# A change to a kernel

A Trainium2 kernel in raw Bass. Each change is traced through the code before it is run; then its result is given, and at the end why.

## The inputs

The reference program's inputs, by name, type and shape:

~~~text
L0_attn_x: float32 [2, 2048, 256]
L0_attn_Wq_w: float32 [256, 256]
L0_attn_Wq_b: float32 [256]
L0_attn_Wk_w: float32 [256, 256]
L0_attn_Wk_b: float32 [256]
L0_attn_Wv_w: float32 [256, 256]
L0_attn_Wv_b: float32 [256]
L0_attn_convq_w: float32 [256, 256, 3]
L0_attn_convq_b: float32 [256]
L0_attn_convk_w: float32 [256, 256, 3]
L0_attn_convk_b: float32 [256]
L0_attn_qproj_w: float32 [256, 512]
L0_attn_qproj_b: float32 [256]
L0_attn_kproj_w: float32 [256, 512]
L0_attn_kproj_b: float32 [256]
L0_attn_tau1_w: float32 [512, 1, 3]
L0_attn_tau1_b: float32 [512]
L0_attn_tau2_w: float32 [16, 512, 1]
L0_attn_tau2_b: float32 [16]
L0_attn_del1_w: float32 [512, 1, 3]
L0_attn_del1_b: float32 [512]
L0_attn_del2_w: float32 [16, 512, 1]
L0_attn_del2_b: float32 [16]
L0_attn_out_w: float32 [256, 256]
L0_attn_out_b: float32 [256]
L0_ffn_weight: float32 [256, 256]
L0_ffn_bias: float32 [256]
L0_ffn_delta_w: float32 [256, 8]
L0_ffn_delta_act: float32 [1]
~~~

## The kernel

This version passes the check below. Parts that the changes do not touch are left out, as marked.

~~~python
from contextlib import ExitStack
import concourse.bass as bass
from concourse import mybir
F32 = mybir.dt.float32
I32 = mybir.dt.int32
F32R = mybir.dt.float32r
BF16 = mybir.dt.bfloat16
ALU = mybir.AluOpType
ACT = mybir.ActivationFunctionType
AX = mybir.AxisListType
P = 128
NB, L, D = 2, 2048, 256
H, DK = 16, 16
CT = D // P
TAPS = 3
LP = L + TAPS - 1
CH = 512
NQ = L // CH
NCHUNK = NB * NQ
TT = CH // P
HG = 4
NG = NB * H // HG
NIT = NG * NQ
KT = L // P
HALF = P // 2
HH = HG // 2
K_PARTS = (0, 0, 1)
Q_PARTS = (0, 1, 0)
TERMS = len(K_PARTS)
ROW_AUG = TERMS * DK
ROW_MAX = ROW_AUG + 2
K_S = ROW_MAX
K_ST = ROW_MAX + 2
VW = DK + 1
ZW = 64
BLOCK = 32
NBLK = D // BLOCK
EPS = 1e-5
TINY = 1e-30
LN2 = 0.6931471805599453
EXPONENT = 0x7F800000
THREE = ((0, 0), (0, 1), (1, 0))
GROUP_DMAS = 2 * (2 * TERMS + 1)
def chain(eng, sem, base=0):
    count = [0]
    def link(instruction):
        count[0] += 1
        instruction.then_inc(sem, 1)
        eng.wait_ge(sem, base + count[0])
    link.count = count
    return link
def high(eng, part, x):
    return eng.tensor_copy(part, x)
def low(eng, part, x, high_part):
    return eng.tensor_tensor(part, x, high_part.bitcast(F32), ALU.subtract)
# ... lines 56 to 74 left out
def layer_kernel(nc, t, out):
    dram = lambda name, shape, dt: nc.dram_tensor(name, shape, dt, kind="Internal").ap()
# ... lines 77 to 83 left out
    with ExitStack() as top:
        def sb(ctx, name, shape, dt=F32):
            return ctx.enter_context(nc.sbuf_tensor(name, shape, dt))
        def sem(name):
            return top.enter_context(nc.semaphore(name))
        ps = top.enter_context(nc.psum_tensor("ps", [P, 8, CH], F32))
# ... lines 90 to 114 left out
        UNITS = HH * TT * NQ
        LEAD = 12
        DEFER = 3
        W_AT, FT_AT = (22, 0), (25, UNITS // 2)
        O_AT = {(27 + n, 8 * a + 5): ("o", n, a) for n in range(2) for a in range(TT)}
# ... lines 120 to 132 left out
        PER = UNITS + 1
        SLOTS = 2 * KT
# ... lines 135 to 140 left out
        nm_max, nm_high, pad_zero, rows_set = sem("nm_max"), sem("nm_high"), sem("pad_zero"), sem("rows_set")
        ROWS_INC = 16 * HG
        mx = sb(top, "mx", [P, 2, 2, HH, TT, NQ])
        s_full, s_free = sem("s_full"), sem("s_free")
        nm_ready, group_loaded = sem("nm_ready"), sem("group_loaded")
        def rows_of(half, count):
            return slice(HALF * half, HALF * half + count)
        def place_of(j, u):
            if j == 0:
                return u % (HH * TT) // HH, u % HH, u // (HH * TT)
            return u // (HH * NQ), u // NQ % HH, u % NQ
        def s_unit(pe, s):
            j, u = items[s]
            if s >= 2:
                pe.wait_ge(s_free, s - 1)
            g, lo = j // NQ, j % NQ * CH
            qt, jh, kc = place_of(j, u)
            if j == 0 and (qt, jh) == (0, 0):
                pe.wait_ge(group_loaded, 16 * GROUP_DMAS * (kc + 1))
            if u == 0 and j % NQ == 0 and j > 0:
                pe.wait_ge(group_loaded, loads_of(g + 1))
            for half in range(2):
                r = rows_of(half, K_S)
                last = nc.tensor.matmul(ps[:, s_bank(s) + half, :], q_set[r, g % 2, jh, lo + qt * P:lo + (qt + 1) * P],
                                        k_set[r, g % 2, jh, kc * CH:(kc + 1) * CH], start=True, stop=True)
            last.then_inc(s_full, 1)
        def max_unit(dve, s):
            j, u = items[s]
            dve.wait_ge(s_full, s + 1)
            qt, jh, kc = place_of(j, u)
            b0 = s_bank(s)
            nc.vector.tensor_reduce(mx[:, j % 2, :, jh, qt, kc], ps[:, b0:b0 + 2, :], AX.X, ALU.max).then_inc(s_free, 1)
        def rows_turn(pe, s):
            j, u = items[s]
            pe.wait_ge(s_free, s - 1)
            pe.wait_ge(nm_ready, j + 1)
            nc.tensor.transpose(ps[:, s_bank(s), 0:P], nm_pad[:].bitcast(F32), ident_f[:]).then_inc(s_full, 1)
        def rows_copy(dve, s):
            j, u = items[s]
            dve.wait_ge(s_full, s + 1)
            if j > 0:
                dve.wait_ge(rows_set, j * ROWS_INC)
            nc.vector.tensor_copy(nm_rows[:], ps[0:2 * HG * TT, s_bank(s), 0:P]).then_inc(s_free, 1)
        def row_maxima(dve, s):
            j, u = items[s]
            dve.wait_ge(s_free, s + 1)
            if j > 0:
                dve.wait_ge(nm_ready, j)
            nc.vector.tensor_reduce(nm[:], mx[:, j % 2].rearrange("p a j q c -> p (a j q) c"), AX.X, ALU.max, negate=True).then_inc(nm_max, 1)
        def split_max(pool, j):
            pool.wait_ge(nm_max, j + 1)
            if j > 0:
                pool.wait_ge(s_full, rows_at[j - 1] + 1)
            cols = nm[:].rearrange("p (h q) -> p h q", h=HG)
            high(nc.gpsimd, nm_parts[:, :, 0], cols).then_inc(nm_high, 1)
            pool.wait_ge(nm_high, j + 1)
            low(nc.gpsimd, nm_parts[:, :, 1], cols, nm_parts[:, :, 0]).then_inc(nm_ready, 1)
        def rows_store(sp, j):
            sp.wait_ge(s_free, rows_at[j] + 1)
            g, lo = j // NQ, j % NQ * CH
            for h in range(HG):
                row = HALF * (h // HH) + ROW_MAX
                sp.dma_start(q_set[row:row + 2, g % 2, h % HH, lo:lo + CH].bitcast(F32).rearrange("t (a l) -> t a l", a=TT),
                             nm_rows[h * 2 * TT:(h + 1) * 2 * TT, :].bitcast(F32)).then_inc(rows_set, 16)
        early = top.enter_context(ExitStack())
        q_sp = sb(early, "q_sp", [P, CT, 2, CH], F32R)
        k_sp = sb(early, "k_sp", [P, CT, 2, CH], F32R)
        td = sb(early, "td", [48, CH])
        d_sp = sb(early, "d_sp", [48, 2, CH], F32R)
        x_c = sb(early, "x_c", [P, 2, CT, CH + TAPS - 1])
        x_p = sb(early, "x_p", [P, 2, 2, CT, CH + TAPS - 1], F32R)
        m_p = sb(early, "m_p", [P, 2, 2, CT, TAPS, D], F32R)
        wv_t = sb(early, "wv_t", [P, CT, D])
        wv_p = sb(early, "wv_p", [P, 2, CT, D], F32R)
        side_bias = sb(early, "side_bias", [P, 2, CT, 3])
        dw_w = sb(early, "dw_w", [P, 2, CT, 2, TAPS])
        dw_b = sb(early, "dw_b", [P, 2, CT, 2])
        pw_w = sb(early, "pw_w", [P, 2, CT * 2, H])
        pw_b = sb(early, "pw_b", [48, 1])
        w_in = sb(early, "w_in", [P, 2, CT, D])
        biases = sb(early, "biases", [P, 3, 2, CT])
        da = sb(early, "da", [P, 1])
        hid = sb(early, "hid", [P, 2, CT, 2, CH])
        qx = sb(early, "qx", [P, CT, CH])
        tau_r = sb(early, "tau_r", [P, CT, CH])
        b_in, b_conv, b_proj = (biases[:, k] for k in range(3))
        v_flat = v_all[:].rearrange("p n h w -> p (n h w)")
        W_CONV, W_PROJ = 2 * CT * TAPS * D, 2 * 2 * CT * D
        conv = v_flat[:, 0:W_CONV].rearrange("p (s m t c) -> p s m t c", s=2, m=CT, t=TAPS)
        proj = v_flat[:, W_CONV:W_CONV + W_PROJ].rearrange("p (s m o) -> p s m o", s=2, m=2 * CT)
        d_t = v_flat[:, W_CONV + W_PROJ:2 * W_CONV + W_PROJ].rearrange("p (s c t o) -> p s c t o", s=2, c=CT, t=TAPS)
        x_loaded = [sem(f"x_loaded{p}") for p in range(2)]
        x_high, x_ready = sem("x_high"), sem("x_ready")
        wv_loaded, wv_high, dw_loaded = sem("wv_loaded"), sem("wv_high"), sem("dw_loaded")
        wv_ready = sem("wv_ready")
        w_loaded = [sem(f"w_loaded{s}") for s in "qk"]
        w_in_loaded = sem("w_in_loaded")
        d_full, d_out = sem("d_full"), sem("d_out")
        m_full, m_out = sem("m_full"), sem("m_out")
        beta_full, bias_set, fd_tanh = sem("beta_full"), sem("bias_set"), sem("fd_tanh")
        fd_loaded, ones_set = sem("fd_loaded"), sem("ones_set")
        mid_ready, tap_done, conv_done, gelu_done = sem("mid_ready"), sem("tap_done"), sem("conv_done"), sem("gelu_done")
        td_full, td_ready = sem("td_full"), sem("td_ready")
        d_high, d_split = sem("d_high"), sem("d_split")
        k_full, k_high, k_split = sem("k_full"), sem("k_high"), sem("k_split")
        q_full, q_evac, q_high, q_split = sem("q_full"), sem("q_evac"), sem("q_high"), sem("q_split")
        v_full, v_evac = sem("v_full"), sem("v_evac")
        k_stored, q_stored = sem("k_stored"), sem("q_stored")
        d_stored, tau_stored, tau_loaded = sem("d_stored"), sem("tau_stored"), sem("tau_loaded")
        N_DW = 8
        v_bank = lambda n, v: 5 if (n, v) == (0, 1) else 2
        TD_BANK = 3
        COMBOS = [(k, c, r) for c in range(CT) for r in range(2) for k in range(2)]
        ONE_EACH = lambda *places: [int(p in places) for p in range(15)]
        PRE_STEP = {2: ONE_EACH(6, 9, 10, 13, 14)} | {n: ONE_EACH(5, 6, 9, 10, 13, 14) for n in range(3, 7)} | {7: [1] * 13 + [0, 0]}
        DVE_PLACES = ((0, 1, 2), (3, 4, 5), (6,), (7, 8, 9), (10,), (11, 12, 13), (14,))
        pre_at, PRE = {}, 0
        for n, counts in PRE_STEP.items():
            for place, count in enumerate(counts):
                pre_at[n, place] = range(PRE, PRE + count)
                PRE += count
        def edges(n):
            q = n % NQ
            cols = [(0, slice(1 if q == 0 else 0, CH - 1 if q == NQ - 1 else CH))]
            if q == 0:
                cols.append((1, slice(0, 1)))
            if q == NQ - 1:
                cols.append((2, slice(CH - 1, CH)))
            return cols
        def x_load(eng, n):
            b, lo = n // NQ, n % NQ * CH
            eng.dma_start(x_c[:, n % 2], t["x_t"][:, :, b, lo:lo + CH + TAPS - 1].rearrange("c p l -> p c l")).then_inc(x_loaded[n % 2], 16)
        with nc.Block() as block:
            @block.sync
            def _(sp):
                def store_parts(dst, src, n, o, done):
                    b, lo = n // NQ, n % NQ * CH
                    sp.dma_start(dst[:, b, 2 * HG * o:2 * HG * (o + 1), :, lo:lo + CH].rearrange("t h d l -> (h d) t l"),
                                 src[:, o].bitcast(F32)).then_inc(done, 16)
                for s in (1, 0):
                    side = "qk"[s]
                    sp.dma_start(proj[:, s, CT:], t[f"proj{side}"].rearrange("(a p) o -> p a o", p=P)[:, CT:]).then_inc(w_loaded[s], 16)
                    sp.dma_start(conv[:, s], t[f"conv{side}"].rearrange("(a p) t c -> p a t c", p=P)).then_inc(w_loaded[s], 16)
                    sp.dma_start(proj[:, s, :CT], t[f"proj{side}"].rearrange("(a p) o -> p a o", p=P)[:, :CT]).then_inc(w_in_loaded, 16)
                    sp.dma_start(w_in[:, s], t[f"w{side}"].rearrange("(a p) i -> p a i", p=P)).then_inc(w_in_loaded, 16)
                sp.dma_start(biases[:], t["biases"]).then_inc(w_in_loaded, 16)
                x_load(sp, 0)
                sp.dma_start(wv_t[:], t["wv"].rearrange("(a p) o -> p a o", p=P)).then_inc(wv_loaded, 16)
                sp.dma_start(bv_bc[:], t["bv"].partition_broadcast(P)).then_inc(wv_loaded, 16)
                x_load(sp, 1)
                for n in range(NCHUNK):
                    b, lo = n // NQ, n % NQ * CH
                    if n + 2 < NCHUNK:
                        sp.wait_ge(conv_done, 8 * n + 8)
                        sp.wait_ge(x_ready, n + 1)
                        x_load(sp, n + 2)
                    sp.wait_ge(td_ready, n + 1)
                    sp.dma_start(tau_rows[b, :, lo:lo + CH], td[0:H, :]).then_inc(tau_stored, 16)
                    sp.wait_ge(tau_stored, 16 * (n + 1))
                    if n > 0:
                        sp.wait_ge(q_evac, CT * n)
                    for o in range(CT):
                        src = tau_rows[b, 2 * HG * o:2 * HG * (o + 1), lo:lo + CH].unsqueeze(1).broadcast_to([2 * HG, DK, CH])
                        sp.dma_start(tau_r[:, o], src).then_inc(tau_loaded, 16)
                    if 0 < n <= NQ:
                        sp.wait_ge(k_stored, 16 * CT * n)
                        sp.wait_ge(q_stored, 16 * CT * n)
                        sp.wait_ge(d_stored, 16 * n)
                        if n > 1:
                            sp.wait_ge(group_loaded, 16 * GROUP_DMAS * (n - 1))
                        group_load(sp, 0, group_loaded, slice((n - 1) * CH, n * CH))
                    for o in range(CT):
                        sp.wait_ge(k_split, CT * n + o + 1)
                        store_parts(k_parts, k_sp, n, o, k_stored)
                    if n == NCHUNK - 1:
                        rows_store(sp, 0)
                    sp.wait_ge(d_split, n + 1)
                    sp.dma_start(delta_parts[:, b, :, lo:lo + CH].rearrange("t h l -> h t l"), d_sp[32:32 + H].bitcast(F32)).then_inc(d_stored, 16)
                    for o in range(CT):
                        sp.wait_ge(q_split, CT * n + o + 1)
                        store_parts(q_parts, q_sp, n, o, q_stored)
            @block.gpsimd
            def _(pool):
                nc.gpsimd.memset(ident_f[:], 0.0).then_inc(ident_ready, 1)
                nc.gpsimd.memset(eps_col[:], EPS).then_inc(ident_ready, 1)
                nc.gpsimd.memset(nm_pad[:].bitcast(F32), 0.0).then_inc(pad_zero, 1)
                pool.wait_ge(ident_ready, 2)
                nc.gpsimd.affine_select(out=ident_f[:], in_=ident_f[:], compare_op=ALU.not_equal, fill=1.0, base=0,
                                        pattern=[[-1, P]], channel_multiplier=1).then_inc(ident_ready, 1)
                def split_low(n):
                    pool.wait_ge(x_high, n + 1)
                    low(nc.gpsimd, x_p[:, n % 2, 1], x_c[:, n % 2], x_p[:, n % 2, 0]).then_inc(x_ready, 1)
                    pool.wait_ge(x_ready, n + 1)
                for n, ones in enumerate((k_set[:].bitcast(F32), q_set[:].bitcast(F32), v_all[:, :, :, DK:VW])):
                    if n == 2:
                        split_low(0)
                        pool.wait_ge(beta_full, 2)
                    nc.gpsimd.memset(ones, 1.0).then_inc(ones_set, 1)
                    pool.wait_ge(ones_set, n + 1)
                pool.wait_ge(pad_zero, 1)
                for n in range(NCHUNK):
                    if n + 1 < NCHUNK:
                        split_low(n + 1)
                    pool.wait_ge(d_high, n + 1)
                    low(nc.gpsimd, d_sp[32:32 + H, 1], td[32:32 + H], d_sp[32:32 + H, 0]).then_inc(d_split, 1)
                    pool.wait_ge(d_split, n + 1)
                    if n == NCHUNK - 2:
                        split_max(pool, 0)
                    for o in range(CT):
                        pool.wait_ge(q_high, CT * n + o + 1)
                        low(nc.gpsimd, q_sp[:, o, 1], qx[:, o], q_sp[:, o, 0]).then_inc(q_split, 1)
                        pool.wait_ge(q_split, CT * n + o + 1)
            @block.scalar
            def _(act):
                act.dma_start(fd[:], t["ffn_dw"].rearrange("(a p) k -> p a k", p=P)).then_inc(fd_loaded, 16)
                act.dma_start(da[:], t["ffn_da"].partition_broadcast(P)).then_inc(fd_loaded, 16)
                for k, name in enumerate(("tau", "del")):
                    act.dma_start(dw_w[:, k], t[f"{name}1w"].rearrange("(a p) r t -> p a r t", p=P)).then_inc(dw_loaded, 16)
                    act.dma_start(dw_b[:, k], t[f"{name}1b"].rearrange("(a p) r -> p a r", p=P)).then_inc(dw_loaded, 16)
                    act.dma_start(pw_w[:, k], t[f"{name}2w"].rearrange("p (j h) -> p j h", h=H)).then_inc(dw_loaded, 16)
                    act.dma_start(pw_b[32 * k:32 * k + H, :], t[f"{name}2b"].unsqueeze(1)).then_inc(dw_loaded, 16)
                act.wait_ge(fd_loaded, 32)
                nc.scalar.activation(fd[:], fd[:], ACT.Tanh, scale=4.0).then_inc(fd_tanh, 1)
                nc.scalar.activation(da[:], da[:], ACT.Tanh, scale=4.0).then_inc(fd_tanh, 1)
                act.wait_ge(fd_tanh, 2)
                nc.scalar.activation(fd[:], fd[:], ACT.Exp, scale=0.5 * LN2).then_inc(fd_exp, 1)
                nc.scalar.activation(act_factor[:], da[:], ACT.Exp, scale=0.5 * LN2).then_inc(fd_exp, 1)
                def split_high(n):
                    act.wait_ge(x_loaded[n % 2], 16 * (n // 2 + 1))
                    if n >= 2:
                        act.wait_ge(q_full, CT * (n - 1))
                    nc.scalar.activation(x_p[:, n % 2, 0], x_c[:, n % 2], ACT.Copy).then_inc(x_high, 1)
                def middle(n, js):
                    act.wait_ge(x_loaded[n % 2], 16 * (n // 2 + 1))
                    for j in js:
                        k, c, r = COMBOS[j]
                        nc.scalar.activation(hid[:, k, c, r], x_c[:, n % 2, c, 1:1 + CH],
                                             ACT.Identity, bias=dw_b[:, k, c, r:r + 1], scale=dw_w[:, k, c, r, 1:2]).then_inc(mid_ready, 1)
                def gelu(n):
                    for j, (k, c, r) in enumerate(COMBOS):
                        act.wait_ge(conv_done, 8 * n + j + 1)
                        nc.scalar.activation(hid[:, k, c, r], hid[:, k, c, r], ACT.Gelu).then_inc(gelu_done, 1)
                def k_highs(n, o):
                    act.wait_ge(k_full, CT * n + o + 1)
                    if n > 0:
                        act.wait_ge(k_stored, 16 * CT * n)
                    for which, cols in edges(n):
                        last = nc.scalar.activation(k_sp[:, o, 0, cols], ps[:, o, cols], ACT.Identity, bias=side_bias[:, 1, o, which:which + 1])
                    last.then_inc(k_high, 1)
                act.wait_ge(dw_loaded, 16 * N_DW)
                split_high(0)
                middle(0, range(8))
                gelu(0)
                act.wait_ge(bias_set, 1)
                for o in range(CT):
                    k_highs(0, o)
                for n in range(NCHUNK):
                    act.wait_ge(td_full, n + 1)
                    if n > 0:
                        act.wait_ge(tau_stored, 16 * n)
                        act.wait_ge(d_split, n)
                    nc.scalar.activation(td[0:H, :], ps[0:H, TD_BANK, :], ACT.Sigmoid, bias=pw_b[0:H, :])
                    nc.scalar.activation(td[32:32 + H, :], ps[32:32 + H, TD_BANK, :], ACT.Sigmoid, bias=pw_b[32:32 + H, :]).then_inc(td_ready, 1)
                    if n + 1 < NCHUNK:
                        middle(n + 1, range(4))
                    if n > 0:
                        k_highs(n, 0)
                    if n + 1 < NCHUNK:
                        middle(n + 1, range(4, 8))
                    if n > 0:
                        k_highs(n, 1)
                    act.wait_ge(td_ready, n + 1)
                    if n > 0:
                        act.wait_ge(d_stored, 16 * n)
                    nc.scalar.activation(d_sp[32:32 + H, 0], td[32:32 + H, :], ACT.Copy).then_inc(d_high, 1)
                    if n + 1 < NCHUNK:
                        split_high(n + 1)
                        gelu(n + 1)
                    for o in range(CT):
                        act.wait_ge(q_evac, CT * n + o + 1)
                        if n > 0:
                            act.wait_ge(q_stored, 16 * CT * n)
                        nc.scalar.activation(q_sp[:, o, 0], qx[:, o], ACT.Copy).then_inc(q_high, 1)
                nc.scalar.activation(warm_exp[:], eps_col[:], ACT.Exp)
            @block.vector
            def _(dve):
                def tap(n, which, js):
                    for j in js:
                        k, c, r = COMBOS[j]
                        y_ = hid[:, k, c, r]
                        dve.wait_ge(mid_ready if which == 0 else tap_done, 8 * n + j + 1)
                        nc.vector.scalar_tensor_tensor(y_, x_c[:, n % 2, c, which:which + CH], dw_w[:, k, c, r, which:which + 1], y_, ALU.mult, ALU.add
                                                       ).then_inc(tap_done if which == 0 else conv_done, 1)
                def k_lows(n, o):
                    dve.wait_ge(k_high, CT * n + o + 1)
                    for which, cols in edges(n):
                        last = nc.vector.scalar_tensor_tensor(k_sp[:, o, 1, cols], ps[:, o, cols], side_bias[:, 1, o, which:which + 1],
                                                              k_sp[:, o, 0, cols].bitcast(F32), ALU.add, ALU.subtract)
                    last.then_inc(k_split, 1)
                def v_bias(n, v):
                    dve.wait_ge(v_full, 2 * n + v + 1)
                    if n == 0:
                        dve.wait_ge(ones_set, 3)
                    nc.vector.tensor_tensor(
                        v_all[:, n * TT + 2 * v:n * TT + 2 * v + 2, :, 0:DK], ps[:, v_bank(n, v), :].rearrange("p (a h d) -> p a h d", a=2, h=H),
                        bv_bc[:].rearrange("p (h d) -> p h d", h=H).unsqueeze(1).broadcast_to([P, 2, H, DK]), ALU.add).then_inc(v_evac, 1)
                def q_scale(n, o):
                    dve.wait_ge(q_full, CT * n + o + 1)
                    dve.wait_ge(tau_loaded, 32 * (n + 1))
                    if n > 0:
                        dve.wait_ge(q_split, CT * n)
                    for which, cols in edges(n):
                        last = nc.vector.scalar_tensor_tensor(qx[:, o, cols], ps[:, o, cols], side_bias[:, 0, o, which:which + 1],
                                                              tau_r[:, o, cols], ALU.add, ALU.mult)
                    last.then_inc(q_evac, 1)
                def m_split(s, order):
                    for t_ in range(TAPS):
                        n = TAPS * order + t_
                        dve.wait_ge(m_full, n + 1)
                        src, parts = ps[:, 3 * order + t_, :].rearrange("p (c o) -> p c o", c=CT), [m_p[:, k, s, :, t_, :] for k in range(2)]
                        if s == 0:
                            high(nc.vector, parts[0], src).then_inc(m_out, 1)
                            dve.wait_ge(m_out, 2 * n + 1)
                            low(nc.vector, parts[1], src, parts[0]).then_inc(m_out, 1)
                        else:
                            nc.vector.tensor_scalar(parts[0], src, DK ** -0.5, None, ALU.mult).then_inc(m_out, 1)
                            dve.wait_ge(m_out, 2 * n + 1)
                            nc.vector.scalar_tensor_tensor(parts[1], src, DK ** -0.5, parts[0].bitcast(F32), ALU.mult, ALU.subtract).then_inc(m_out, 1)
                link = chain(dve, dve_chain)
                def side_bias_of(s, order):
                    dve.wait_ge(beta_full, order + 1)
                    beta = ps[:, 6 + order, 0:CT * 3].rearrange("p (g k) -> p g k", k=3)
                    bias = side_bias[:, s]
                    link(nc.vector.tensor_reduce(bias[:, :, 0], beta, AX.X, ALU.add))
                    link(nc.vector.tensor_tensor(bias[:, :, 0], bias[:, :, 0], b_proj[:, s], ALU.add))
                    for k in (1, 2):
                        last = nc.vector.tensor_tensor(bias[:, :, k], bias[:, :, 0], beta[:, :, 2 * k - 2], ALU.subtract)
                        if s == 1 or k == 1:
                            link(last)
                    if s == 1:
                        last = nc.vector.tensor_scalar(bias, bias, DK ** -0.5, None, ALU.mult)
                    last.then_inc(bias_set, 1)
                    dve.wait_ge(bias_set, order + 1)
                dve.wait_ge(w_in_loaded, 16 * 5)
                for order, s in enumerate((1, 0)):
                    for t_ in range(TAPS):
                        dve.wait_ge(d_full, TAPS * order + t_ + 1)
                        for c in range(CT):
                            src = ps[:, 3 * order + t_, D * c:D * (c + 1)]
                            if t_ == 1:
                                nc.vector.tensor_tensor(d_t[:, s, c, t_, :], src, proj[:, s, c, :], ALU.add).then_inc(d_out, 1)
                            else:
                                nc.vector.tensor_copy(d_t[:, s, c, t_, :], src).then_inc(d_out, 1)
                m_split(1, 0)
                dve.wait_ge(wv_loaded, 32)
                high(nc.vector, wv_p[:, 0], wv_t[:]).then_inc(wv_high, 1)
                dve.wait_ge(wv_high, 1)
                low(nc.vector, wv_p[:, 1], wv_t[:], wv_p[:, 0]).then_inc(wv_ready, 1)
                dve.wait_ge(dw_loaded, 16 * N_DW)
                tap(0, 0, range(8))
                m_split(0, 1)
                side_bias_of(1, 0)
                tap(0, 2, range(8))
                for o in range(CT):
                    k_lows(0, o)
                def pre_max(n, place):
                    for s in (s for p in DVE_PLACES[place] for s in pre_at.get((n, p), ())):
                        j, u = items[s]
                        if u == "rows":
                            rows_copy(dve, s)
                            continue
                        max_unit(dve, s)
                        if u == UNITS - 1:
                            row_maxima(dve, s)
                for n in range(NCHUNK):
                    more = n + 1 < NCHUNK
                    if more:
                        tap(n + 1, 0, range(4))
                    pre_max(n, 0)
                    if n > 0:
                        k_lows(n, 0)
                    if more:
                        tap(n + 1, 0, range(4, 8))
                    pre_max(n, 1)
                    if n > 0:
                        k_lows(n, 1)
                        v_bias(n, 0)
                    else:
                        side_bias_of(0, 1)
                        v_bias(n, 0)
                    pre_max(n, 2)
                    if more:
                        tap(n + 1, 2, range(4))
                    pre_max(n, 3)
                    v_bias(n, 1)
                    pre_max(n, 4)
                    if more:
                        tap(n + 1, 2, range(4, 8))
                    q_scale(n, 0)
                    pre_max(n, 5)
                    q_scale(n, 1)
                    pre_max(n, 6)
            @block.tensor
            def _(pe):
                half = lambda n: ps[:, n // 2, (n % 2) * D:(n % 2 + 1) * D]
                for order, s in enumerate((1, 0)):
                    pe.wait_ge(w_loaded[s], 32)
                    for t_ in range(TAPS):
# ... lines 549 to 562 left out
                def beta(s, order):
                    for o in range(CT):
                        cols = slice(P * o, P * (o + 1))
                        for k in range(TAPS):
                            group = [(d_t[:, s, c, k, cols], b_in[:, s, c:c + 1]) for c in range(CT)]
                            if k == 1:
                                group += [(proj[:, s, CT + m, cols], b_conv[:, s, m:m + 1]) for m in range(CT)]
                            for n, (w, v) in enumerate(group):
                                last = nc.tensor.matmul(ps[:, 6 + order, o * 3 + k:o * 3 + k + 1], w, v, start=(n == 0), stop=(n == len(group) - 1))
                    last.then_inc(beta_full, 1)
                def project(n, side, o, done, place):
                    terms = [(c, tap, k) for c in range(CT) for tap in range(TAPS) for k in THREE]
                    for m, (c, tap, (kw, kx_)) in enumerate(terms):
                        mm = nc.tensor.matmul(ps[:, o, :], m_p[:, kw, side, c, tap, P * o:P * (o + 1)], x_p[:, n % 2, kx_, c, tap:tap + CH],
                                              start=(m == 0), stop=(m == len(terms) - 1))
                        if m == len(terms) - 1:
                            mm.then_inc(done, 1)
                        if m % 6 == 5:
                            pre_scores(n, place + m // 6)
                def values(n, v):
                    if n > 0:
                        pe.wait_ge(v_evac, 2 * n + v)
                    for a in range(2):
                        terms = [(c, k) for c in range(CT) for k in THREE]
                        lo = 1 + (2 * v + a) * P
                        for m, (c, (kx_, kw)) in enumerate(terms):
                            last = nc.tensor.matmul(ps[:, v_bank(n, v), D * a:D * (a + 1)], x_p[:, n % 2, kx_, c, lo:lo + P],
                                                    wv_p[:, kw, c, :], start=(m == 0), stop=(m == len(terms) - 1))
                    last.then_inc(v_full, 1)
                def pointwise(n):
                    if n > 0:
                        pe.wait_ge(td_ready, n)
                    for j, (k, c, r) in enumerate(COMBOS):
                        pe.wait_ge(gelu_done, 8 * n + j + 1)
                        last = nc.tensor.matmul(ps[32 * k:32 * k + H, TD_BANK, :], pw_w[:, k, 2 * c + r, :], hid[:, k, c, r, :],
                                                start=(j < 2), stop=(j >= 6))
                    last.then_inc(td_full, 1)
                def pre_scores(n, place):
                    for s in pre_at.get((n, place), ()):
                        if items[s][1] == "rows":
                            rows_turn(pe, s)
                        else:
                            s_unit(pe, s)
# ... lines 606 to 647 left out
        CD = TT * D
# ... lines 649 to 654 left out
        A_INC = 16 * (HG + CT)
        Z_SETS = ((0, NQ), (NQ, NQ + 2), (NQ + 2, NQ + 3), (NQ + 3, NCHUNK))
        z_set_of = lambda n: next(k for k, (lo, hi) in enumerate(Z_SETS) if lo <= n < hi)
        def z_load(sp, k):
            for n in range(*Z_SETS[k]):
                sp.dma_start(z[:, n], z_rows[n].rearrange("g h (s e) -> (g h s) e", e=ZW)).then_inc(z_loaded[k], 16)
        def z_reciprocal(dve, k):
            lo, hi = Z_SETS[k]
            dve.wait_ge(z_loaded[k], 16 * (hi - lo))
            nc.vector.reciprocal(rz[:, lo:hi], z[:, lo:hi]).then_inc(z_ready, 1)
        def z_store(sp, k):
            sp.wait_ge(z_ready, k + 1)
            for n in range(*Z_SETS[k]):
                sp.dma_start(rz_rows[n].rearrange("g h (s e) -> (g h s) e", e=ZW), rz[:, n]).then_inc(z_stored[k], 16)
        def chunk_load(sp, n):
            p, k = n % 2, z_set_of(n)
            sp.dma_start(x_in[:, p], t["x"][n * CH:(n + 1) * CH, :].rearrange("(a p) d -> p a d", p=P)).then_inc(x_in_loaded[p], 16)
            for g in range(HG):
                i = n // NQ * (HG * NQ) + g * NQ + n % NQ
                half = slice(64 * (g % 2), 64 * (g % 2) + 64)
                src = att[i].rearrange("(h r) q -> h r q", h=HG)[:, 0:DK, :]
                sp.dma_start(a_t[p][half, g // 2, :], src).then_inc(a_loaded[p], 16)
            sp.wait_ge(z_stored[k], 16 * (Z_SETS[k][1] - Z_SETS[k][0]))
            for c in range(CT):
                src = rz_rows[n, 2 * c:2 * (c + 1)].rearrange("g h q -> (g h) q").unsqueeze(1).broadcast_to([2 * HG, DK, CH])
                sp.dma_start(r_t[p][:, c, :], src).then_inc(a_loaded[p], 16)
        with ExitStack() as s3:
# ... lines 682 to 688 left out
            EARLY = 4
# ... lines 690 to 712 left out
            AHEAD = 2
            E_BUFS = 4
            ST_BUFS = 3
# ... lines 716 to 727 left out
            TILES = KT * HG
            Z_AT = NIT // NB
            LAST = (NIT - 1) * KT
            PROJECT_AT = {x0 + a: (n, a) for n, x0 in ((2, LAST - 2), (3, LAST + 2), (4, LAST + 11)) for a in range(TT)}
            ROOT_AT = {LAST - 1: (0, 1), LAST + 5: (2,), LAST + 9: (3,)}
            PVW = CH // 2
            st_bank = lambda n: 1 + n % ST_BUFS
            with nc.Block() as block:
                @block.tensor
                def _(pe):
                    def block_of(dst, p, a):
                        nc.tensor.matmul(dst, ones3[:], bias3[:, 0, 0, :], start=True, stop=False)
                        nc.tensor.matmul(dst, ident_f[:], x_in[:, p, a, :], start=False, stop=False)
                        for c in range(CT):
                            last = nc.tensor.matmul(dst, a_t[p][:, c, P * a:P * (a + 1)], wo_t[:, c, :], start=False, stop=(c == CT - 1))
                        return last
                    def loaded(n):
                        pe.wait_ge(x_in_loaded[n % 2], 16 * (n // 2 + 1))
                        pe.wait_ge(a_norm, n + 1)
# ... lines 747 to 769 left out
                    def st(x, jh):
                        i, kt = x // KT, x % KT
                        g, lo = i // NQ, i % NQ * CH
                        if kt == 0 and jh == 0:
                            pe.wait_ge(rows_set, ROWS_INC * (i + 1))
                        for half in range(2):
                            n = HG * x + HH * jh + half
                            if n >= ST_BUFS:
                                pe.wait_ge(e_ready, n - ST_BUFS + 1)
                            r = rows_of(half, K_ST)
                            nc.tensor.matmul(ps[:, st_bank(n), :], k_set[r, g % 2, jh, kt * P:(kt + 1) * P],
                                             q_set[r, g % 2, jh, lo:lo + CH], start=True, stop=True).then_inc(st_full, 1)
# ... lines 782 to 795 left out
                    def project(n, a):
                        if a == 0:
                            loaded(n)
                            if n < EARLY:
                                pe.wait_ge(s_free, len(items))
                            else:
                                pe.wait_ge(y_ready, 3 if n == EARLY else n)
                        last = block_of(tok(o_bank(n), a), n % 2, a)
                        if a % 2:
                            last.then_inc(o_full, 1)
                    def transposed(n):
                        pe.wait_ge(xq_ready, n + 1)
                        if n >= 2:
                            pe.wait_ge(t_evac, 2 * n - 2)
                        else:
                            pe.wait_ge(y_ready, EARLY)
                        dst = ps[:, t_bank(n), :].bitcast(BF16)
                        for a in range(TT):
                            for c in range(CT):
                                col = (a * CT + c) * P
                                last = nc.tensor.transpose(dst[:, col:col + P], xq_of[n % 4][:, a, P * c:P * (c + 1)], ident_b[:])
                        last.then_inc(t_full, 1)
# ... lines 818 to 867 left out
                    def root_of(k, n):
                        act.wait_ge(mean[k], n + 1)
                        nc.scalar.activation(std[:, k, n % 2], mv[:, k, n % 2, :, 1], ACT.Sqrt, bias=eps_col[:]).then_inc(root[k], 1)
                    def norm(k, n, bank0, dst, done):
                        p = n % 2
                        root_of(k, n)
                        act.wait_ge(affine[k], n + 1)
                        if k == 0 and n >= 5:
                            act.wait_ge(f_full, 2 * n - 8)
                        for a in range(TT):
                            last = nc.scalar.activation(dst[:, a], tok(bank0, a), ACT.Identity, scale=rstd[:, k, p, a:a + 1], bias=shift[:, k, p, a:a + 1])
                        last.then_inc(done, 1)
                    def finish(n):
                        if n >= 2:
                            act.wait_ge(out_stored[n % 2], 16 * (n // 2))
                        norm(1, n, f_bank(n), o_sb[:, n % 2], out_ready)
                    def turn(n):
                        for k in range(2):
                            act.wait_ge(t_full, n + 1)
                            if n >= 2:
                                act.wait_ge(f_full, 2 * n - 2)
                            nc.scalar.activation(xq_t[:, n % 2, 2 * k:2 * k + 2].rearrange("p a c q -> p (a c q)"),
                                                 ps[:, t_bank(n), :].bitcast(BF16)[:, 2 * k * D:2 * (k + 1) * D], ACT.Copy).then_inc(t_evac, 1)
                    def evacuate(i):
                        act.wait_ge(pv_done, KT * (i + 1))
                        if i > 0:
                            act.wait_ge(att_stored, 32 * i)
                        nc.scalar.activation(ev[:], ps[:, 0, :], ACT.Copy).then_inc(att_evac, 1)
# ... lines 896 to 918 left out
                def _(dve):
# ... lines 920 to 946 left out
                    W_STEP = 6
# ... lines 948 to 953 left out
                    def link_and_run(instruction):
                        w_link(instruction)
                        run_items(cursor[0], cursor[0] + W_STEP)
                        cursor[0] += W_STEP
# ... lines 958 to 982 left out
                    def scale_shift(k, n):
                        p = n % 2
                        dve.wait_ge(root[k], n + 1)
                        nc.vector.reciprocal(rstd[:, k, p], std[:, k, p]).then_inc(chain_norm[k], 1)
                        dve.wait_ge(chain_norm[k], shift_at(k, n))
                        nc.vector.scalar_tensor_tensor(shift[:, k, p], mv[:, k, p, :, 0], -1.0, rstd[:, k, p], ALU.mult, ALU.mult).then_inc(affine[k], 1)
# ... lines 989 to 992 left out
                    def scales(n):
                        dve.wait_ge(y_ready, n + 1)
                        link(nc.vector.tensor_reduce(p2, blocks(y_of[n % 5]), AX.X, ALU.max, apply_absolute_value=True))
                        link(nc.vector.tensor_scalar(p2, p2, TINY, None, ALU.max))
                        link(nc.vector.tensor_scalar(p2.bitcast(I32), p2.bitcast(I32), EXPONENT, None, ALU.bitwise_and))
                        link(nc.vector.tensor_scalar(sc, p2, 0.25, act_factor[:], ALU.mult, ALU.mult))
                        link(nc.vector.reciprocal(rs, sc))
                        link(nc.vector.tensor_tensor(blocks(work[:]), blocks(y_of[n % 5]), wide(rs), ALU.mult))
                    def steps(n):
                        link(nc.vector.tensor_scalar(work[:], work[:], 6.0, -6.0, ALU.min, ALU.max))
                        link(nc.vector.tensor_scalar(scr[:].bitcast(I32), work[:].bitcast(I32), EXPONENT, None, ALU.bitwise_and))
                        link(nc.vector.tensor_scalar(scr[:], scr[:], 1.0, 0.75 * 2.0**23, ALU.max, ALU.mult))
                    def rounds(n):
                        link(nc.vector.tensor_tensor(work[:], work[:], scr[:], ALU.add))
                        link(nc.vector.tensor_tensor(work[:], work[:], scr[:], ALU.subtract))
                        if n >= 4:
                            dve.wait_ge(t_full, n - 3)
                        nc.vector.tensor_tensor(blocks(xq_of[n % 4]), blocks(work[:]), wide(p2), ALU.mult).then_inc(xq_ready, 1)
                        dve.wait_ge(xq_ready, n + 1)
                    def normalised(n):
                        p = n % 2
                        dve.wait_ge(affine[0], n + 1)
                        if n == 2:
                            dve.wait_ge(v_ready, 4 * NG)
                        for a in range(TT):
                            src = y_of[n][:, a] if n < 2 else tok(o_bank(n), a)
                            last = nc.vector.tensor_scalar(y_of[n][:, a], src, rstd[:, 0, p, a:a + 1], shift[:, 0, p, a:a + 1], ALU.mult, ALU.add)
                        last.then_inc(y_ready, 1)
# ... lines 1021 to 1051 left out
                @block.gpsimd
                def _(pool):
                    def refill(g, c):
                        b, h0 = g // (H // HG), g % (H // HG) * HG
                        nc.gpsimd.tensor_copy(v_grp[:, 4 * c:4 * (c + 1), :, 0:VW],
                                              v_all[:, b * KT + 4 * c:b * KT + 4 * (c + 1), h0:h0 + HG, :]).then_inc(v_ready, 1)
                    def biases():
                        pool.wait_ge(ffn_loaded, 16 * 4)
                        link = chain(pool, bias_cut)
                        link(nc.gpsimd.memset(bias3[:], 0.0))
                        link(nc.gpsimd.memset(ones3[:], 0.0))
                        link(nc.gpsimd.tensor_copy(ident_b[:], ident_f[:]))
                        for k, row in enumerate((0, 32, 64)):
# ... lines 1065 to 1067 left out
                            if k < 2:
                                link(nc.gpsimd.tensor_copy(cut[:], bias_in[:]))
                                link(nc.gpsimd.tensor_copy(cut_f[:], cut[:]))
                                link(nc.gpsimd.tensor_tensor(bias_in[:], bias_in[:], cut_f[:], ALU.subtract))
                        pool.sem_inc(bias_ready, 1)
                    def normalise(n):
                        p = n % 2
                        pool.wait_ge(a_loaded[p], A_INC * (n // 2 + 1))
                        nc.gpsimd.tensor_tensor(a_t[p], a_t[p], r_t[p], ALU.mult).then_inc(a_norm, 1)
                    nc.gpsimd.memset(v_grp[:], 0.0).then_inc(v_zero, 1)
                    pool.wait_ge(v_zero, 1)
                    for c in range(4):
                        refill(0, c)
                    biases()
                    for i in range(NIT):
# ... lines 1083 to 1086 left out
                        for c in range(4):
                            if c == 2 and i + 1 < NIT:
                                split_max(pool, i + 1)
                            if i % NQ == NQ - 1 and i + 1 < NIT:
                                pool.wait_ge(pv_done, KT * i + 4 * (c + 1))
                                refill(g + 1, c)
                    for n in range(EARLY, NCHUNK):
# ... lines 1094 to 1096 left out
                    def att_store(i):
                        sp.wait_ge(att_evac, i + 1)
                        sp.dma_start(att[i], ev[:]).then_inc(att_stored, 16)
                        n, g = i // (HG * NQ) * NQ + i % NQ, i // NQ % HG
                        sp.dma_start(z_rows[n, g], ev[DK:P:2 * DK, :]).then_inc(att_stored, 16)
                    def out_store(n):
                        sp.wait_ge(out_ready, n + 1)
                        sp.dma_start(out[n * CH:(n + 1) * CH, :].rearrange("(a p) d -> p a d", p=P), o_sb[:, n % 2]).then_inc(out_stored[n % 2], 16)
                    def next_load(n):
                        if n < EARLY:
                            sp.wait_ge(s_free, o_at[n - 2, TT - 1] + 1)
                        else:
                            sp.wait_ge(o_full, 2 * n - 6)
                        chunk_load(sp, n)
# ... lines 1111 to 1160 left out
def kernel(**inputs):
# ... lines 1162 to 1184 left out
    t = {k[3:]: nc.dram_tensor(k, v.shape, mybir.dt.from_np(v.dtype), kind="ExternalInput").ap() for k, v in arrays.items()}
    out = nc.dram_tensor("out", (NB * L, D), F32, kind="ExternalOutput").ap()
# ... lines 1187 to 1190 left out
~~~

## The check

Each version is built for the chip and then run in the instruction-level simulator with its race detector on. The run must end, and the outputs must be finite and agree with the reference within bounds. A version can fail by a data race, a semaphore race, a deadlock, NaN or inf, wrong values, a read of memory that it has not written, or a refusal by the build. The simulator fills memory that was never written with NaN and refuses most reads of bytes that still belong to an earlier tile.

## Change 1, to the kernel above

~~~diff
--- before.py
+++ after.py
@@ -341,11 +341,11 @@
                 for n in range(NCHUNK):
                     if n + 1 < NCHUNK:
                         split_low(n + 1)
+                    if n == NCHUNK - 1:
+                        split_max(pool, 0)
                     pool.wait_ge(d_high, n + 1)
                     low(nc.gpsimd, d_sp[32:32 + H, 1], td[32:32 + H], d_sp[32:32 + H, 0]).then_inc(d_split, 1)
                     pool.wait_ge(d_split, n + 1)
-                    if n == NCHUNK - 2:
-                        split_max(pool, 0)
                     for o in range(CT):
                         pool.wait_ge(q_high, CT * n + o + 1)
                         low(nc.gpsimd, q_sp[:, o, 1], qx[:, o], q_sp[:, o, 0]).then_inc(q_split, 1)
~~~

### Trace

1. The single hunk moves `split_max(pool, 0)` in the GpSimd loop. It ran at `n == NCHUNK - 2` (n = 6) after the `d_split` wait, and now runs at `n == NCHUNK - 1` (n = 7) before `pool.wait_ge(d_high, n + 1)`. It touches `nm`, `nm_parts`, `nm_max`, `nm_high` and `nm_ready`, and through its consumers `s_full`, `s_free`, `rows_set`, `d_high`, `d_split`, `q_high` and `q_split`.

2. New pool order: `d_split` reaches 7, then the q lows of chunk 6 (needing `q_high` 13 and 14), then `split_max`, then the wait `d_high >= 8`. At n = 7 `split_low` is skipped, since 8 < 8 is false. So `nm_ready = 1` now depends on `q_high >= 14`, and `d_split = 8` still follows it.

3. Item numbering. `UNITS = 2*4*4 = 32`, `PER = 33`. `PRE_STEP[2]` gives 5 items at places 6, 9, 10, 13, 14 (s = 0 to 4). Chunks 3 to 6 give 6 each at places 5, 6, 9, 10, 13, 14: s = 5-10, 11-16, 17-22, 23-28. Chunk 7 gives places 0 to 12 as s = 29 to 41. PRE = 42.

4. Which s is the "rows" item of j = 0? `items`, `rows_at`, `nm_parts` and the TensorE chunk loop (lines 606 to 647) are left out. The printed lines give a bound: `rows_turn` waits `nm_ready >= 1`, which needs `nm_max`, raised by `row_maxima` at `u == UNITS - 1`. That unit comes after 31 others, so its s is at least 31, which is chunk 7, place 2 or later. The rows item comes after it, so s >= 32, place 3 or later. It must lie below PRE, because `rows_store(sp, 0)` runs inside this block at n = 7.

5. This resolves an apparent mismatch. The old call at pool trip n = 6 already blocked until VectorE reached `pre_max(7, 0)` or later. The q lows of chunk 6 sat behind it, so `q_split` 13 and 14 came late. They now come earlier.

6. Can `q_high >= 14` depend on `nm_ready`, closing a cycle? ScalarE raises it at the end of trip 6, after `q_evac >= 14` and `q_stored >= 192`.
 - `q_evac` comes from `q_scale(6, 1)`, which needs `q_full` 14, `tau_loaded` 224 and `q_split >= 12`, all from chunk 6 or earlier.
 - Earlier in trip 6 ScalarE runs `split_high(7)` and `gelu(7)`, needing `conv_done` up to 64 from `tap(7, 2, ...)` in VectorE trip 6.
 - VectorE trip 6 handles only s = 23 to 28, all before the rows item.
 - `q_stored >= 192` is the chunk 5 store.
 None of these reaches `nm_ready`, so this chain has no cycle.

7. Can `nm_max` depend on pool work now placed after `split_max`? That work is the d low and q lows of chunk 7. The old order also had all of these after `split_max`, so no new edge arises. Their waiters are SyncE stores (`d_split >= 8`, `q_split` 15 and 16), which come after `rows_store(sp, 0)` in the SyncE queue. The change only lifts the chunk 6 q lows ahead of `split_max`.

8. SyncE path to the score units: trip 6 ends on `q_split` 13 and 14, now released without waiting for `nm_max`. Trip 7 then loads `tau_r` after `q_evac >= 14`, stores k after `k_split` 15 and 16, and `rows_store` waits `s_free >= rows_at[0] + 1`. `rows_copy` supplies that after `rows_turn`, which needs `nm_ready`, reachable by steps 6 and 7.

9. Race on `nm`: written by `row_maxima` with `.then_inc(nm_max, 1)`, read after `pool.wait_ge(nm_max, j + 1)`. Its next write, for j = 1, waits `dve.wait_ge(nm_ready, j)`, raised by the last read. Both edges move with the call.

10. Race on the `nm_parts` bytes. The zero fill of `nm_pad` is covered by `pool.wait_ge(pad_zero, 1)` before the loop. High to low is ordered by `pool.wait_ge(nm_high, j + 1)`. The TensorE transpose reads after `pe.wait_ge(nm_ready, j + 1)`.

11. Neighbours on GpSimd. The Trainium skill, "GPSIMD Engine Reference", says consecutive Pool instructions are not a barrier between cores. Before the call stands `pool.wait_ge(q_split, 14)`, a completion wait. After it, the `nm_ready` low has no pool wait, but the next instruction touches only `d_sp` and `td`, which are disjoint buffers. In the old place it was likewise followed by work on `q_sp` and `qx`.

12. Did the old position order anything indirectly? The q lows of chunk 6 read `qx` and `q_sp[:, o, 0]` under `q_high` and write `q_sp[:, o, 1]`. The chunk 5 store of `q_sp` is covered by `act.wait_ge(q_stored, 16 * CT * n)` ahead of `q_high`. The overwrite of `qx` in `q_scale(7)` waits `q_split >= 14` directly.

13. Counts: the call still runs once for j = 0. `nm_high` and `nm_ready` reach 1 before `split_max(pool, i + 1)` continues from 2. No operand, shape or space changes.

14. Weighing: no cycle and no lost ordering appears in the printed lines. The riskiest new dependence is `rows_turn` waiting on `nm_ready` behind `q_high >= 14`, closed because every producer of that count belongs to trip 6 or earlier (step 6). The riskiest access is the read of `nm`, closed by `pool.wait_ge(nm_max, j + 1)`. The version is expected to pass.

Verdict before the run: it passes the check (chance of passing: 93 in 100).

### Result

The version failed with a data race.

~~~text
RaceCondition: Serialization hazard (Pool instruction with Q7 core 2 reading SBUF partitions 32-47 then Pool instruction with Q7 core 0 reading SBUF partitions 32-47): the earlier instruction is Pool instruction #43 and engine Pool is only synchronized with Pool instructions through #42 when the current instruction issues; two Q7 cores both reading, or both writing, the same 16 SBUF partitions at the same time can corrupt data and hang the Pool engine (seen on trn2 hardware). Make the Pool engine wait for the earlier instruction's completion before it issues the current one.
Earlier instruction:
I-393 :  PL TensorTensor wait:S[nm_high]>=1 out=[dt.float32r@nm_pad_set+4:[[128, 128], [8, 4], [1, 4]]] in=[dt.float32@nm_set:[[16, 128], [1, 16]], dt.float32@nm_pad_set:[[128, 128], [8, 4], [1, 4]]] op=AluOpType.subtract  update:S[nm_ready]++1
Current instruction:
I-395 :  PL TensorTensor wait:S[d_high]>=8 out=[dt.float32r@d_sp_set+33280:[[1024, 16], [1, 512]]] in=[dt.float32@td_set+16384:[[512, 16], [1, 512]], dt.float32@d_sp_set+32768:[[1024, 16], [1, 512]]] op=AluOpType.subtract  update:S[d_split]++1
~~~

## Trying a fix

The message names two Pool subtractions. The earlier, #43, is the `low` in `split_max(pool, 0)`: it waits `nm_high` >= 1, covers 128 partitions from 0 and raises `nm_ready`. The current one is the `d_sp` low of the last chunk, waiting `d_high` >= 8. Its operands start at partition 32, so its core 0 serves 32-47, which core 2 serves in #43. Both can read there at once; disjoint buffers, the argument of step 11, do not help. The moved call stands directly before this low, and `d_high` does not order it after #43; Pool is synchronized only through #42. Formerly the full-partition q lows and their `q_split` waits stood between. A repair must supply a Pool wait for `nm_ready` >= 1 after the moved call; it is needed only there.

~~~diff
--- before.py
+++ after.py
@@ -344,4 +344,6 @@
                     if n == NCHUNK - 1:
                         split_max(pool, 0)
+                    if n == NCHUNK - 1:
+                        pool.wait_ge(nm_ready, 1)
                     pool.wait_ge(d_high, n + 1)
                     low(nc.gpsimd, d_sp[32:32 + H, 1], td[32:32 + H], d_sp[32:32 + H, 0]).then_inc(d_split, 1)
~~~

The wait holds the `d_sp` low until #43 has completed, so the two core mappings no longer overlap. Pool itself raises `nm_ready` to 1 just before, with nothing further needed, so no cycle is added; its next increment comes later in the same queue. The `d_split` wait already separates the d low from the chunk 7 q lows. What remains is a fault in left-out lines that this message hid, which looks unlikely. Chance of passing: 94 in 100.

The patched version passed the check.

The pass confirms that waiting for `nm_ready` before the `d_sp` low closes the reported overlap; the patched version was not run on a chip. It cures the fault, since Pool now waits for the earlier instruction itself to complete. The changed place of the call is kept in full. Given up is only the overlap of that low with the end of `split_max`. The printed lines show no other place to mend. The try says that a repair must wait for `nm_ready`, which is too strict: a Pool wait for the completion of a Pool compute instruction queued after #43 also serves, as the `q_split` waits did in the old order.

## Why change 1 failed

The deciding rule comes from the message: two Q7 cores must not both read, or both write, the same 16 partitions at once, which can corrupt data and hang the Pool engine, as seen on trn2 hardware. No shared tensor is needed. Before the change, every `d_sp` low in the loop followed a completion wait on the preceding Pool instruction, through `x_ready` or, in the last trip, `q_split`.

The trace in hindsight. Step 11 visited the right pair and closed it wrongly: "the next instruction touches only `d_sp` and `td`, which are disjoint buffers. In the old place it was likewise followed by work on `q_sp` and `qx`." It assumed that Pool neighbours conflict only through shared bytes, and that the old and new successors were alike.

The printed slices show that they differ: `q_sp[:, o, 1]` spans all partitions from 0, while `d_sp[32:32 + H, 1]` starts at partition 32.

Step 14 therefore named the wrong access as riskiest, and its "no lost ordering" is false. The counts in steps 3, 6 and 8 hold on recount. The patched version passed, so no second fault showed.

To carry over. When a move changes which GpSimd instructions, or which Pool waits, stand before another GpSimd instruction, compare the partition ranges as well as the tensors. If two ranges that both instructions read, or both write, overlap but start at different partitions, so that different cores serve the same 16 partitions, check that between them stands an explicit Pool drain or a Pool wait for the completion of the earlier instruction, or of a Pool compute instruction queued after it.
